# Loading the degree row for the mesh MLP in two parts, the first issued ahead of the edge stage

A Trainium2 kernel in raw Bass, reviewed for correctness before it was run.

## The reference

~~~python
import numpy as np
import jax
import jax.numpy as jnp
def _softmax(x, axis=-1):
    return jax.nn.softmax(x, axis=axis)
def _gelu(x):
    return jax.nn.gelu(x, approximate=True)
def _silu(x):
    return jax.nn.silu(x)
def _sigmoid(x):
    return jax.nn.sigmoid(x)
def _layernorm(x, axis=-1, eps=1e-05):
    m = jnp.mean(x, axis=axis, keepdims=True)
    v = jnp.var(x, axis=axis, keepdims=True)
    return (x - m) / jnp.sqrt(v + eps)
def _scatter_add(tgt, idx, src, axis=0):
    return tgt.at[idx].add(src)
def _segment_sum(src, seg, n):
    return jax.ops.segment_sum(src, seg, n)
kernel_name = 'mk_gnn_resnorm_d4_gnn_r16_b71bc1'
def setup_inputs(seed: int=0):
    np.random.seed(seed)
    _w = jnp.asarray
    def _rec_inputs():
        import jax
        import jax.numpy as jnp
        _gk = jax.random.key(seed)
        x = -0.0003713 + 1 * jax.random.normal(jax.random.fold_in(_gk, 1), (6250, 128), jnp.float32)
        _s = jax.random.randint(jax.random.fold_in(_gk, 2), (50000,), 0, 6250, jnp.int32)
        _d = jax.random.randint(jax.random.fold_in(_gk, 3), (50000,), 0, 6250, jnp.int32)
        _loop = jnp.arange(6250, dtype=jnp.int32)
        src = jnp.concatenate([_s, _d, _loop])
        dst = jnp.concatenate([_d, _s, _loop])
        _o = jnp.argsort(dst, stable=True)
        src = src[_o]
        dst = dst[_o]
        return (x, src, dst)
    x, src, dst = _rec_inputs()
    def _L0_gnn_setup():
        import jax, jax.numpy as jnp
        import numpy as np
        N = 6250
        E = 37500
        D_IN = 128
        D = 128
        L = 3
        def gru_cell(m, h, w_ih, w_hh, b_ih, b_hh):
            gi = m @ w_ih.T + b_ih
            gh = h @ w_hh.T + b_hh
            ir, iz, inn = jnp.split(gi, 3, axis=-1)
            hr, hz, hn = jnp.split(gh, 3, axis=-1)
            r = jax.nn.sigmoid(ir + hr)
            z = jax.nn.sigmoid(iz + hz)
            n = jnp.tanh(inn + r * hn)
            return (1.0 - z) * n + z * h
        key = jax.random.key(seed)
        ks = jax.random.split(key, 10)
        s = 1.0 / np.sqrt(D)
        x = jax.random.normal(ks[0], (N, D_IN), dtype=jnp.float32)
        edge_index = jax.random.randint(ks[1], (2, E), 0, N, dtype=jnp.int64)
        lin_w = jax.random.normal(ks[2], (D, D_IN), dtype=jnp.float32) * (1.0 / np.sqrt(D_IN))
        lin_b = jnp.zeros((D,), dtype=jnp.float32)
        weight = jax.random.normal(ks[3], (L, D, D), dtype=jnp.float32) * s
        w_ih = jax.random.normal(ks[4], (3 * D, D), dtype=jnp.float32) * s
        w_hh = jax.random.normal(ks[5], (3 * D, D), dtype=jnp.float32) * s
        b_ih = jnp.zeros((3 * D,), dtype=jnp.float32)
        b_hh = jnp.zeros((3 * D,), dtype=jnp.float32)
        return {'x': x, 'lin_w': lin_w, 'lin_b': lin_b, 'weight': weight, 'w_ih': w_ih, 'w_hh': w_hh, 'b_ih': b_ih, 'b_hh': b_hh, 'edge_index': edge_index}
    _L0_gnn_all = _L0_gnn_setup()
    _L0_gnn_in = {k: v for k, v in _L0_gnn_all.items() if k in ('lin_w', 'lin_b', 'weight', 'w_ih', 'w_hh', 'b_ih', 'b_hh')}
    del _L0_gnn_all
    def _L1_gnn_setup():
        import jax, jax.numpy as jnp
        import numpy as np
        N, M, E = (3125, 6250, 50000)
        F_IN, F_OUT = (128, 128)
        BN_EPS = 1e-05
        key = jax.random.key(seed)
        ks = jax.random.split(key, 7)
        x = jax.random.normal(ks[0], (N, F_IN), dtype=jnp.float32)
        row = jax.random.randint(ks[1], (E,), 0, N)
        col = jax.random.randint(ks[2], (E,), 0, M)
        hyperedge_index = jnp.stack([row, col]).astype(jnp.int32)
        hyperedge_weight = jax.random.uniform(ks[3], (M,), dtype=jnp.float32) + 0.5
        W = jax.random.normal(ks[4], (F_IN, F_OUT), dtype=jnp.float32) / np.sqrt(F_IN)
        b = jax.random.normal(ks[5], (F_OUT,), dtype=jnp.float32) * 0.02
        gamma = jnp.ones((F_OUT,), dtype=jnp.float32)
        beta = jnp.zeros((F_OUT,), dtype=jnp.float32)
        return {'x': x, 'hyperedge_index': hyperedge_index, 'hyperedge_weight': hyperedge_weight, 'W': W, 'b': b, 'gamma': gamma, 'beta': beta}
    _L1_gnn_all = _L1_gnn_setup()
    _L1_gnn_in = {k: v for k, v in _L1_gnn_all.items() if k in ('hyperedge_weight', 'W', 'b', 'gamma', 'beta')}
    del _L1_gnn_all
    def _L2_gnn_setup():
        import jax, jax.numpy as jnp
        import numpy as np
        N_NODES = 6250
        D_IN = 128
        D_OUT = 128
        N_EDGES = 100000
        BN_EPS = 1e-05
        def _glorot(key, fan_in, fan_out):
            limit = np.sqrt(6.0 / (fan_in + fan_out))
            return jax.random.uniform(key, (fan_in, fan_out), jnp.float32, -limit, limit)
        key = jax.random.key(seed)
        k_x, k_e, k0, k1, k2 = jax.random.split(key, 5)
        x = jax.random.normal(k_x, (N_NODES, D_IN), jnp.float32)
        edge_index = jax.random.randint(k_e, (2, N_EDGES), 0, N_NODES, jnp.int64)
        return {'x': x, 'edge_index': edge_index, 'kernel': _glorot(k0, D_IN, D_OUT), 'kernel1': _glorot(k1, D_IN, D_IN), 'kernel2': _glorot(k2, D_IN, D_IN), 'gamma': jnp.ones((D_IN,), jnp.float32), 'beta': jnp.zeros((D_IN,), jnp.float32)}
    _L2_gnn_all = _L2_gnn_setup()
    _L2_gnn_in = {k: v for k, v in _L2_gnn_all.items() if k in ('kernel', 'kernel1', 'kernel2', 'gamma', 'beta')}
    del _L2_gnn_all
    def _L3_gnn_setup():
        import jax, jax.numpy as jnp
        import numpy as np
        N_NODES = 3125
        N_EDGES = 50000
        D = 128
        def _mlp(h, W1, b1, W2, b2):
            return jax.nn.relu(h @ W1 + b1) @ W2 + b2
        key = jax.random.key(seed)
        ks = jax.random.split(key, 6)
        s = 0.05
        x = jax.random.normal(ks[0], (N_NODES, D), dtype=jnp.float32)
        edge_index = jax.random.randint(ks[1], (2, N_EDGES), 0, N_NODES, dtype=jnp.int64)
        We1 = jax.random.normal(ks[2], (2 * D, D), dtype=jnp.float32) * s
        be1 = jnp.zeros((D,), dtype=jnp.float32)
        We2 = jax.random.normal(ks[3], (D, D), dtype=jnp.float32) * s
        be2 = jnp.zeros((D,), dtype=jnp.float32)
        Wn1 = jax.random.normal(ks[4], (2 * D, D), dtype=jnp.float32) * s
        bn1 = jnp.zeros((D,), dtype=jnp.float32)
        Wn2 = jax.random.normal(ks[5], (D, D), dtype=jnp.float32) * s
        bn2 = jnp.zeros((D,), dtype=jnp.float32)
        return {'x': x, 'edge_index': edge_index, 'We1': We1, 'be1': be1, 'We2': We2, 'be2': be2, 'Wn1': Wn1, 'bn1': bn1, 'Wn2': Wn2, 'bn2': bn2}
    _L3_gnn_all = _L3_gnn_setup()
    _L3_gnn_in = {k: v for k, v in _L3_gnn_all.items() if k in ('We1', 'be1', 'We2', 'be2', 'Wn1', 'bn1', 'Wn2', 'bn2')}
    del _L3_gnn_all
    return {'x': x, 'src': src, 'dst': dst, 'L0_gnn_lin_w': _L0_gnn_in['lin_w'], 'L0_gnn_lin_b': _L0_gnn_in['lin_b'], 'L0_gnn_weight': _L0_gnn_in['weight'], 'L0_gnn_w_ih': _L0_gnn_in['w_ih'], 'L0_gnn_w_hh': _L0_gnn_in['w_hh'], 'L0_gnn_b_ih': _L0_gnn_in['b_ih'], 'L0_gnn_b_hh': _L0_gnn_in['b_hh'], 'L1_gnn_hyperedge_weight': _L1_gnn_in['hyperedge_weight'], 'L1_gnn_W': _L1_gnn_in['W'], 'L1_gnn_b': _L1_gnn_in['b'], 'L1_gnn_gamma': _L1_gnn_in['gamma'], 'L1_gnn_beta': _L1_gnn_in['beta'], 'L2_gnn_kernel': _L2_gnn_in['kernel'], 'L2_gnn_kernel1': _L2_gnn_in['kernel1'], 'L2_gnn_kernel2': _L2_gnn_in['kernel2'], 'L2_gnn_gamma': _L2_gnn_in['gamma'], 'L2_gnn_beta': _L2_gnn_in['beta'], 'L3_gnn_We1': _L3_gnn_in['We1'], 'L3_gnn_be1': _L3_gnn_in['be1'], 'L3_gnn_We2': _L3_gnn_in['We2'], 'L3_gnn_be2': _L3_gnn_in['be2'], 'L3_gnn_Wn1': _L3_gnn_in['Wn1'], 'L3_gnn_bn1': _L3_gnn_in['bn1'], 'L3_gnn_Wn2': _L3_gnn_in['Wn2'], 'L3_gnn_bn2': _L3_gnn_in['bn2']}
def reference(x, src, dst, L0_gnn_lin_w, L0_gnn_lin_b, L0_gnn_weight, L0_gnn_w_ih, L0_gnn_w_hh, L0_gnn_b_ih, L0_gnn_b_hh, L1_gnn_hyperedge_weight, L1_gnn_W, L1_gnn_b, L1_gnn_gamma, L1_gnn_beta, L2_gnn_kernel, L2_gnn_kernel1, L2_gnn_kernel2, L2_gnn_gamma, L2_gnn_beta, L3_gnn_We1, L3_gnn_be1, L3_gnn_We2, L3_gnn_be2, L3_gnn_Wn1, L3_gnn_bn1, L3_gnn_Wn2, L3_gnn_bn2):
    import jax
    import jax.numpy as jnp
    def _L0_gnn_ref(x, lin_w, lin_b, weight, w_ih, w_hh, b_ih, b_hh, edge_index):
        import jax, jax.numpy as jnp
        import numpy as np
        N = 6250
        E = 37500
        D_IN = 128
        D = 128
        L = 3
        def gru_cell(m, h, w_ih, w_hh, b_ih, b_hh):
            gi = m @ w_ih.T + b_ih
            gh = h @ w_hh.T + b_hh
            ir, iz, inn = jnp.split(gi, 3, axis=-1)
            hr, hz, hn = jnp.split(gh, 3, axis=-1)
            r = jax.nn.sigmoid(ir + hr)
            z = jax.nn.sigmoid(iz + hz)
            n = jnp.tanh(inn + r * hn)
            return (1.0 - z) * n + z * h
        h = x @ lin_w.T + lin_b
        src, dst = (edge_index[0], edge_index[1])
        n_nodes = h.shape[0]
        for i in range(weight.shape[0]):
            m = h @ weight[i]
            agg = jax.ops.segment_sum(m[src], dst, num_segments=n_nodes)
            h = gru_cell(agg, h, w_ih, w_hh, b_ih, b_hh)
        return h
    def _L1_gnn_ref(x, hyperedge_index, hyperedge_weight, W, b, gamma, beta):
        import jax, jax.numpy as jnp
        import numpy as np
        N, M, E = (3125, 6250, 50000)
        F_IN, F_OUT = (128, 128)
        BN_EPS = 1e-05
        row = hyperedge_index[0]
        col = hyperedge_index[1]
        num_nodes = x.shape[0]
        num_edges = hyperedge_weight.shape[0]
        h = x @ W
        D = jax.ops.segment_sum(hyperedge_weight[col], row, num_segments=num_nodes)
        D_inv = jnp.where(D > 0, 1.0 / D, 0.0)
        B = jax.ops.segment_sum(jnp.ones_like(col, dtype=h.dtype), col, num_segments=num_edges)
        B_inv = jnp.where(B > 0, 1.0 / B, 0.0)
        e_feat = B_inv[:, None] * jax.ops.segment_sum(h[row], col, num_segments=num_edges)
        out = D_inv[:, None] * jax.ops.segment_sum(e_feat[col], row, num_segments=num_nodes)
        out = out + b
        mean = out.mean(axis=0)
        var = out.var(axis=0)
        out = gamma * (out - mean) * jax.lax.rsqrt(var + BN_EPS) + beta
        return jax.nn.relu(out)
    def _L2_gnn_ref(x, edge_index, kernel, kernel1, kernel2, gamma, beta):
        import jax, jax.numpy as jnp
        import numpy as np
        N_NODES = 6250
        D_IN = 128
        D_OUT = 128
        N_EDGES = 100000
        BN_EPS = 1e-05
        def _glorot(key, fan_in, fan_out):
            limit = np.sqrt(6.0 / (fan_in + fan_out))
            return jax.random.uniform(key, (fan_in, fan_out), jnp.float32, -limit, limit)
        N = x.shape[0]
        mean = jnp.mean(x, axis=0)
        var = jnp.var(x, axis=0)
        xn = (x - mean) * jax.lax.rsqrt(var + BN_EPS) * gamma + beta
        mapped = xn @ kernel
        s1 = jnp.tanh(jnp.sum(xn @ kernel1 * xn, axis=1))
        s2 = jnp.tanh(jnp.sum(xn @ kernel2 * xn, axis=1))
        src, dst = (edge_index[0], edge_index[1])
        e = jax.nn.leaky_relu(s1[src] + s2[dst], negative_slope=0.01)
        emax = jax.ops.segment_max(e, src, num_segments=N)
        emax = jnp.where(jnp.isfinite(emax), emax, 0.0)
        ee = jnp.exp(e - emax[src])
        denom = jax.ops.segment_sum(ee, src, num_segments=N)
        attn = ee / jnp.maximum(denom[src], 1e-16)
        out = jax.ops.segment_sum(attn[:, None] * mapped[dst], src, num_segments=N)
        return jax.nn.relu(out)
    def _L3_gnn_ref(x, edge_index, We1, be1, We2, be2, Wn1, bn1, Wn2, bn2):
        import jax, jax.numpy as jnp
        import numpy as np
        N_NODES = 3125
        N_EDGES = 50000
        D = 128
        def _mlp(h, W1, b1, W2, b2):
            return jax.nn.relu(h @ W1 + b1) @ W2 + b2
        src = edge_index[0]
        dst = edge_index[1]
        e_in = jnp.concatenate([x[src], x[dst]], axis=-1)
        edge_new = _mlp(e_in, We1, be1, We2, be2)
        agg = jax.ops.segment_sum(edge_new, dst, num_segments=x.shape[0])
        mesh_new = _mlp(jnp.concatenate([x, agg], axis=-1), Wn1, bn1, Wn2, bn2)
        return x + mesh_new
    edge_index = jnp.stack([src, dst])
    x = _layernorm(x + _L0_gnn_ref(x, L0_gnn_lin_w, L0_gnn_lin_b, L0_gnn_weight, L0_gnn_w_ih, L0_gnn_w_hh, L0_gnn_b_ih, L0_gnn_b_hh, edge_index), axis=-1)
    x = _layernorm(x + _L1_gnn_ref(x, edge_index, L1_gnn_hyperedge_weight, L1_gnn_W, L1_gnn_b, L1_gnn_gamma, L1_gnn_beta), axis=-1)
    x = _layernorm(x + _L2_gnn_ref(x, edge_index, L2_gnn_kernel, L2_gnn_kernel1, L2_gnn_kernel2, L2_gnn_gamma, L2_gnn_beta), axis=-1)
    x = _layernorm(x + _L3_gnn_ref(x, edge_index, L3_gnn_We1, L3_gnn_be1, L3_gnn_We2, L3_gnn_be2, L3_gnn_Wn1, L3_gnn_bn1, L3_gnn_Wn2, L3_gnn_bn2), axis=-1)
    return x
_drawn_inputs = setup_inputs
def setup_inputs(seed=0):
    import zlib
    import numpy as np
    out = dict(_drawn_inputs(seed))
    spreads = {'L0_gnn_lin_b': (0.0, 0.1),
     'L0_gnn_b_ih': (0.0, 0.1),
     'L0_gnn_b_hh': (0.0, 0.1),
     'L1_gnn_gamma': (1.0, 0.2),
     'L1_gnn_beta': (0.0, 0.1),
     'L2_gnn_gamma': (1.0, 0.2),
     'L2_gnn_beta': (0.0, 0.1),
     'L3_gnn_be1': (0.0, 0.1),
     'L3_gnn_be2': (0.0, 0.1),
     'L3_gnn_bn1': (0.0, 0.506),
     'L3_gnn_bn2': (0.0, 0.1)}
    factors = {'L1_gnn_b': 8.0, 'L2_gnn_kernel1': 8.0}
    for name, (base, spread) in spreads.items():
        noise = np.random.default_rng([zlib.crc32(name.encode()), seed]).standard_normal(out[name].shape)
        drawn = base * np.exp(spread * noise) if base else spread * noise
        out[name] = jnp.asarray(drawn.astype(out[name].dtype))
    for name, factor in factors.items():
        out[name] = (out[name] * factor).astype(out[name].dtype)
    return out
~~~

## The kernel before

This version passed the check below.

Parts that the change does not touch are left out, as marked.

~~~python
import math
from contextlib import ExitStack
import concourse.bass as bass
from concourse import mybir
F32 = mybir.dt.float32
F32R = mybir.dt.float32r
F16 = mybir.dt.float16
BF16 = mybir.dt.bfloat16
I32 = mybir.dt.int32
I16 = mybir.dt.int16
U8 = mybir.dt.uint8
ALU = mybir.AluOpType
ACT = mybir.ActivationFunctionType
AX_X = mybir.AxisListType.X
P = 128
N = 6250
E = 106250
NB = (N + P - 1) // P
NBP = 52
NP = NBP * P
CB = 2
CN = CB * P
NODE_ITERS = NP // (2 * CN)
NC = 2 * NODE_ITERS
EC = 832
E_FULL = E // EC
CH = 8
T = -(-((E + NB * (P - 1)) // P) // (2 * CH)) * 2 * CH
CHUNKS = T // CH
HOT = 4
PEELED = 4
EDGE_LOOPS = (CHUNKS - PEELED) // HOT - 1
TP = T + 2 * CH
assert TP == -(-T // P) * P
W = 132
SC = 16
EDGE_TILES = P * EC // P
PAD_NODE = NB * P
NODE_BITS = 13
TG = -(-T // P)
MASKB = 128
ST = 250
NST = N // ST
EPS = 1e-5
GRU_LAYERS = 3
RUN = 289
HALO = RUN - 1
EXT = NB * P
EXT_BLOCKS = NBP - NB
assert (E - 1) // RUN <= NP - EXT
GROUPS = 13
GW = NP // GROUPS
KT = 4
TURNS = NBP // KT
TW = KT * GW
ROW = NBP * GW
CELLS = GROUPS * P * ROW
assert CELLS % GW == 0 and CELLS & (1 << 17) - 1 == 0 and P * EC < 1 << 17
RING = 4
SL = 8
SLW = EC // SL
SLE = P * SLW
SHIFTS = 12
TRIES = HALO // SHIFTS
BACK = [min(SLW, HALO - d * SLW) for d in range(-(-HALO // SLW))]
assert HALO % SHIFTS == 0 and TRIES % 4 == 0 and RUN > SLW and SL * SLE == P * EC
ZEROED = [(GROUPS - 1, 0, 1), (2, 3, 4, 5), (6, 7, 8, 9, 10, 11)]
PASS_TURNS = GROUPS * TURNS
AW = P + 2
RELAID = 2
KEPT = SL - RELAID
PIECES = []
for reach in (10, 11, 12):
    PIECES.append(-(-(E * GW * reach // N + (-256 if reach == 12 else 256)) // P) - KEPT * SLW - sum(PIECES))
PIECES.append(RELAID * SLW - sum(PIECES))
assert min(PIECES) > 8
SCATTER_ORDER = (0, 1, 3, 2)
UNITS = [SLW] * KEPT + [PIECES[k] for k in SCATTER_ORDER]
FIRST_ORDER = list(range(GROUPS - 2)) + [GROUPS - 1]
FIRST_LAST = GROUPS - 2
EXT_FROM = len(FIRST_ORDER) * TURNS
LAST_FROM = EXT_FROM + len(FIRST_ORDER)
FIRST_TURNS = LAST_FROM + TURNS
LOOPED = 4
ATT_STEPS = 6
BEHIND = 4
EDGE_PASS = 6
NORM_LAG = 5
REAL_CHUNKS = -(-N // CN)
VECTORS = 14
LOW = 12
DX = EXT_BLOCKS * P
class Count:
    def __init__(self, sem, base):
        self.sem, self.base = sem, base
def wait(eng, sem, value):
    if isinstance(value, int) and value <= 0:
        return
    if isinstance(sem, Count):
        eng.wait_ge(sem.sem, value + sem.base)
    else:
        eng.wait_ge(sem, value)
def turns(eng, count, body, peeled=1):
    for i in range(peeled):
        body(i)
    with eng.Fori(peeled, count) as i:
        body(i)
def gnn(nc, d):
    ctx = ExitStack()
    with ctx:
        def sb(name, shape, dt=F32):
            return ctx.enter_context(nc.sbuf_tensor(name, shape, dt))
        def sem(name):
            return ctx.enter_context(nc.semaphore(name))
        def dram(name, shape, dt=F32):
            return nc.dram_tensor(name, shape, dt, kind="Internal").ap()
        def sb_as(name, other, shape, dt=F32):
            with nc.sbuf_tensor(other, [shape[0], math.prod(shape[1:])], F32R) as t:
                pass
            return t, sb(name, shape, dt)
        lower_r, x_nm = sb_as("x_nm", "lower_r", [P, NBP, P])
        lower_late, x_fm = sb_as("x_fm", "lower_late", [P, NP])
        acc = sb("acc", [P, NBP * W])
        stage_r, stage = sb_as("stage", "stage_r", [P, NBP * W])
        tiles_r, big = sb_as("big", "tiles_r", [P, 2 * NP])
        gather_idx = sb("gather_idx", [P, TP], I32)
        local = sb("local", [P, TP])
# ... lines 128 to 155 left out
        st6 = sb("st6", [P, 2, CB, 6])
        row0 = sb("row0", [1, P])
        ext_f = sb("ext_f", [P, 40 + 3 * SL])
        ext_i = sb("ext_i", [P, 24 + 2 * SL], I32)
# ... lines 160 to 165 left out
        ps = ctx.enter_context(nc.psum_tensor("ps", [P, 8, 512], F32))
        acc_nm = acc[:, :].rearrange("p (b w) -> p b w", w=W)
        stage_nm = stage[:, :].rearrange("p (b w) -> p b w", w=W)
        stage_rows = stage[:, 0:NP].rearrange("p (b f) -> p b f", f=P)
        upper_rows = stage_r[:, 0:NP].rearrange("p (b f) -> p b f", f=P)
        lower_rows = lower_r[:, :].rearrange("p (b f) -> p b f", f=P)
# ... lines 172 to 181 left out
        edge_a = [acc[:, k * S8:(k + 1) * S8] for k in range(8)]
        edge_b = [big[:, k * S8:(k + 1) * S8] for k in range(6)]
        packed, dst_s, src_s, int_a = [edge_a[k][:, 0:EC].bitcast(I32) for k in range(4)]
        bins = edge_a[6][:, 0:EC]
# ... lines 186 to 188 left out
        KEYS = SLW + HALO
        keyx = stage[:, NBP * W - SL * KEYS:NBP * W].rearrange("p (s c) -> p s c", s=SL)
        spill = big[:, 6 * S8:6 * S8 + HALO]
        assert 6 * S8 + HALO <= NP
        tail = NP + 14 * CN
        EQ_W = SHIFTS * SLW
        eq = [big[:, tail + k * EQ_W // 2:tail + (k + 1) * EQ_W // 2].bitcast(BF16)[:, 0:SHIFTS * SLW]
              .rearrange("p (m c) -> p m c", c=SLW) for k in range(4)]
        assert SHIFTS * SLW <= EQ_W
        h = tail + 4 * (EQ_W // 2)
        count_b, base = big[:, h:h + MASKB], big[:, h + MASKB:h + 2 * MASKB]
        tiny = big[:, h + 2 * MASKB:h + 2 * MASKB + 24]
        tiny_i = big[:, h + 2 * MASKB + 24:h + 2 * MASKB + 32].bitcast(I32)
        assert h + 2 * MASKB + 32 <= 2 * NP and EQ_W % 2 == 0
        diag = scan[:, 0:MASKB]
        def slabs(t):
# ... lines 205 to 212 left out
        extra_n, extra = edge_b[4][:, 0:EC], edge_b[5][:, 0:EC]
        tile_ge = big[:, NP + 6 * CN:NP + 6 * CN + TP]
        pair_rows, pair_a, pair_b = [acc[:, 4 * EC + k * TP:4 * EC + (k + 1) * TP].bitcast(I32)
                                     .rearrange("p (g e) -> p g e", g=TG) for k in range(3)]
        pair_f = big[:, NP + 6 * CN + TP:NP + 6 * CN + 2 * TP].rearrange("p (g e) -> p g e", g=TG)
        pair_src = big[:, tail + TP:tail + 2 * TP].rearrange("p (g e) -> p g e", g=TG)
        blk0_h = big[:, tail:tail + EC // 2].bitcast(F16)
        mask_h = [edge_b[2 + s][:, 0:EC // 2].bitcast(F16) for s in range(2)]
        assert 4 * EC + 3 * TP <= NBP * W and 6 * CN + 2 * TP <= 14 * CN and 2 * TP <= 4 * (EQ_W // 2)
        hot_low, hot_block = onehot[:, 0:EXT_BLOCKS, :], onehot[:, EXT_BLOCKS:2 * EXT_BLOCKS, 0:NBP]
        pair_idx = sb("pair_idx", [P, TG], I32)
        pair_blk = sb("pair_blk", [P, TG])
        flag = sb("flag", [P, 1], I32)
        real_block = sb("real_block", [P, 1])
        raw_w = stage[:, 0:10 * P].rearrange("p (m f) -> p m f", f=P)
        tr_w = stage[:, 10 * P:16 * P].rearrange("p (m f) -> p m f", f=P)
        carry_row = stage[0:1, 16 * P:16 * P + SL * P + 1]
        carry_in = stage[0:1, 16 * P + SL * P + 1:16 * P + SL * P + 1 + 4 * P]
        assert 16 * P + SL * P + 1 + 4 * P <= NBP * W - SL * KEYS
        extra_to, first_dst, extras, extra_base, extra_ends, last_dst = [slab_f[:, k, :] for k in range(6)]
        fwd = onehot[:, 0:2 * len(BACK), :]
        back = onehot[:, 2 * len(BACK):4 * len(BACK), :]
        limits, many = group_f[0:1, 0, 0:GROUPS - 1], group_f[0:1, 1, 0:GROUPS - 1]
        assert 4 * len(BACK) <= 2 * CH
        rows_flat = rows[:, :, :].rearrange("p t w -> p (t w)")
        onehot_flat = onehot[:, :, :].rearrange("p t e -> p (t e)")
        zeros_h = rows_flat.bitcast(F16)[:, 0:TW]
        zeros_b = rows_flat.bitcast(BF16)[:, 0:GW]
        tile32 = [big[:, s * TW:(s + 1) * TW] for s in range(3)] + [rows_flat[:, 0:TW]]
        tile_r = [tiles_r[:, s * TW:(s + 1) * TW] for s in range(3)] + [rows_r[:, 0:TW]]
        raw_on = [onehot_flat.bitcast(F16)[:, s * TW:(s + 1) * TW] for s in range(2)]
        raw_big = raw_on + [big[:, tail + s * TW // 2:tail + (s + 1) * TW // 2].bitcast(F16) for s in range(2)]
        att_rows = x_fm[:, TW:TW + KT * P]
        raw_att = raw_on + [x_fm[:, s * TW // 2:(s + 1) * TW // 2].bitcast(F16) for s in range(2)]
        assert 3 * TW <= NP and 2 * CH * W >= TW and tail + TW <= 2 * NP
        ext_cut = big[:, NP:NP + DX]
        flips = [ps[:, 2 * q:2 * q + 2, :].rearrange("p b f -> p (b f)").bitcast(F16)
                 .rearrange("p (j m c) -> p j m c", j=KT, m=KT) for q in range(2)]
        turned = [big[:, at:at + TW // 2].bitcast(F16).rearrange("p (j m c) -> p j m c", j=KT, m=KT)
                  for at in [tail - (3 - s) * TW // 2 for s in range(3)] + [tail + TW]]
        assert tail - 3 * TW // 2 >= NP + DX and tail + 3 * TW // 2 <= 2 * NP and len(turned) == RING
        weight_sums = degree[:, :, :].rearrange("p t k -> p (t k)")[:, 0:GROUPS * NBP]
        weights_at = NP + DX
        weights_of = [big[:, weights_at + k * GW:weights_at + (k + 1) * GW] for k in range(2)]
        weighed_to = [big[:, at:at + GW] for at in [weights_at + k * GW for k in range(2, 2 + RING)] + [tail + TW, tail + TW + GW]]
        assert weights_at + (2 + RING) * GW <= tail and tail + TW + 2 * GW <= 2 * NP
        edges = dram("edges", (P * EC, 1), I32)
        hyper_row = dram("hyper_row", (NP, 1))
# ... lines 261 to 267 left out
        local_rows = dram("local_rows", (TP, P))
        degree_row = dram("degree_row", (NP, 1))
        stage_end = sem("stage_end")
        boundary = {}
# ... lines 272 to 282 left out
        targets_landed = [S(f"targets_landed{k}") for k in range(2)]
        half_landed = [S(f"half_landed{k}") for k in range(2 * HOT)]
        turned_stored = [S(f"turned_stored{s}") for s in range(RING)]
        weights_landed = [Count(S(f"turned_stored{s}"), 16 * -(-(FIRST_TURNS - s) // RING)) for s in range(2)]
        def weights_before(p, s):
            return (p - 1) * ((GROUPS + 1 - s) // 2)
        TURNED = ["_h0x", 0, 1, 2, "_hp", "_hy", "_hr", "_x2", "_x3"]
        CUT = ["_h0x", "_x3"]
        def F(name, tag):
            return Count(S(name), NC * (CUT if name == "cut" else TURNED).index(tag))
        moves = {"rz_ready": NC, "nh_ready": NC, "r_ready": NC, "z_ready": NC, "n_ready": NC, "n_in": NC,
                 "h_ready": NC, "h_kept": NC, "gru_upper": NC, "gru_copied": NC}
        def Q(name, p):
            return Count(S(name), moves[name] * p)
        MODES = ["fm", "fm", "fm", "fm", "fm", "att"]
        WEIGHED = {1: ((0, 3), (0,)), 2: ((1,), (1, 3)), 3: ((2,), (2,))}
        def upper(out, value):
            return nc.vector.tensor_scalar(out.bitcast(I32), value.bitcast(I32), LOW, LOW, ALU.logical_shift_right,
                                           ALU.logical_shift_left)
        def rest(out, value, cut):
            return nc.vector.tensor_tensor(out, value, cut, ALU.subtract)
        def cslice(c):
            return bass.ds(c * CN, CN)
        def bslice(c):
            return bass.ds(c * CB, CB)
        LIN_B, B_R, B_Z, B_IN, B_HN, HY_B, HY_G, HY_BE, AT_G, AT_BE, N1_B, SCALE, SHIFT = range(13)
        E2_B, MINUS_ONE, PLACE, EPS_COL = 17, 18, 20, 21
        def col(j):
            return cols[:, j:j + 1]
        ring_ohT = stage[:, 0:2 * CH * P].rearrange("p (t e) -> p t e", e=P)
        ring_e = stage[:, 2 * CH * P:4 * CH * P].rearrange("p (t e) -> p t e", e=P)
        targets = [stage[:, (4 + k) * CH * P:(5 + k) * CH * P] for k in range(2)]
        assert 6 * CH * P <= NBP * W and HOT * CH * P <= NP and HOT * CH <= 2 * SC
        row_ring = [big[:, NP + k * CH * P:NP + (k + 1) * CH * P].rearrange("p (t f) -> p t f", f=P) for k in range(HOT)]
        hot_ring = [onehot[:, k * CH:(k + 1) * CH, :] for k in range(2)] + \
            [rows_flat[:, k * CH * P:(k + 1) * CH * P].rearrange("p (t e) -> p t e", e=P) for k in range(2)]
        r_rows = big[:, NP:2 * NP]
        q_nm = big[:, 0:NP]
        block_regs = {}
        def tile_blocks(eng, c, which="block"):
            if (eng, which) not in block_regs:
                block_regs[eng, which] = [eng.alloc_register(f"{which}{u}") for u in range(CH)]
            eng.load(block_regs[eng, which], block_of[0:1, bass.ds(CH * c, CH)])
            return [eng.snap(r, min_val=0, max_val=NB - 1) for r in block_regs[eng, which]]
        def groups(w):
            per = 512 // w
            return [(g, range(g * per, min((g + 1) * per, CH))) for g in range(-(-CH // per))]
        def psum_sum(h, u, w):
            per = 512 // w
            return ps[:, h * -(-CH // per) + u // per, (u % per) * w:(u % per + 1) * w]
        def turns_before(p):
            return PASS_TURNS * p + (len(FIRST_ORDER) if p else 0)
        def groups_before(p):
            return GROUPS * p + (len(FIRST_ORDER) if p else 0)
        def first_pass(eng, body):
            for n, g in enumerate(FIRST_ORDER):
                body(n, g, FIRST_ORDER[n - 1], TURNS * n, 0)
        def first_pass_ext(eng, body):
            for n, g in enumerate(FIRST_ORDER):
                body(n, g, FIRST_ORDER[n - 1], EXT_FROM + n, 0)
        def matrix(eng, p, body):
            before = turns_before(p)
            body(0, GROUPS - 1, before, 0)
            def groups_of(i):
                for n in range(LOOPED):
                    body(1 + n, LOOPED * i + n, before + TURNS * (1 + n), i)
            turns(eng, (GROUPS - 1) // LOOPED, groups_of)
        STEP = LOOPED * TURNS
        def lower_of(p):
            return lower_rows if p < GRU_LAYERS else lower_late_rows
# ... lines 353 to 371 left out
        ALL, HEAD, REST = (0, KT), (0, 1), (1, KT)
# ... lines 373 to 434 left out
        def first_pe(pe):
            def products(out, s, k, m, start, stop):
                tile = tile_r[s][:, m * GW:m * GW + out.shape[1]]
                nc.tensor.matmul(out, upper_rows[:, k, :], tile, start=start, stop=False, skip_group_check=True)
                return nc.tensor.matmul(out, lower_rows[:, k, :], tile, start=False, stop=stop, skip_group_check=True)
            def turn_over(turn, more, blocks):
                wait(pe, S("cast_dve"), turn - 1 + more)
# ... lines 442 to 858 left out
        def norm_dve(n, dve, beside=None):
# ... lines 860 to 866 left out
            def body(i):
# ... lines 868 to 872 left out
                if beside:
                    beside(i)
            turns(dve, NODE_ITERS, body, peeled=2 if beside else 1)
        def norm_act(n, act, beside=None):
            act.wait_ge(S("norm_var"), n + 1)
            nc.scalar.activation(small[:, 1, :], small[:, 0, :], ACT.Sqrt).then_inc(S("norm_std"), 1)
            act.wait_ge(S("norm_cols"), n + 1)
            def body(i):
# ... lines 881 to 885 left out
                if beside:
                    beside(i)
            turns(act, NODE_ITERS, body)
        def safe_inverse_dve(dve, of):
            one = chain(dve)
# ... lines 891 to 917 left out
        NORMS = 3
        out_mv, out_deviated, out_cols = Count(S("norm_var"), NORMS), Count(S("norm_std"), NORMS), Count(S("norm_cols"), NORMS)
        out_rows = Count(S("act_normed"), NODE_ITERS * CB * NORMS)
        def real_blocks(c):
            return range(c * CB, min((c + 1) * CB, NB))
        def vec(ap):
            return ap.rearrange("(p a) -> p a", a=1)
        def tmp(j, s):
            return big[:, NP + (2 * j + s) * CN:NP + (2 * j + s + 1) * CN]
        def tmp_acc(j, s):
            return acc[:, (2 * j + s) * CN:(2 * j + s + 1) * CN]
# ... lines 929 to 936 left out
        def _(sp):
# ... lines 938 to 1013 left out
            for ap, src in ((w_att[:, 0:P], d["L2_gnn_kernel"]), (w_att[:, P:2 * P], d["L2_gnn_kernel1"]),
                            (w_att[:, 2 * P:3 * P], d["L2_gnn_kernel2"]),
                            (w_e1[:, 0:P], d["L3_gnn_We1"][0:P, :]), (w_e1[:, P:2 * P], d["L3_gnn_We1"][P:2 * P, :]),
                            (w_e2, d["L3_gnn_We2"]), (w_n1[:, 0:P], d["L3_gnn_Wn1"][0:P, :]),
                            (w_n1[:, P:2 * P], d["L3_gnn_Wn1"][P:2 * P, :]), (w_n2, d["L3_gnn_Wn2"]),
                            (be1_rows, d["L3_gnn_be1"].rearrange("(a n) -> a n", a=1).to_broadcast([P, P]))):
                sp.dma_start(ap, src).then_inc(S("sp_moved"), 16)
            sp.wait_ge(S("sp_moved"), 16 * 10)
            end_stage(sp, nc.sync)
            matrix_sp(3, sp)
            end_stage(sp, nc.sync)
            sp.wait_ge(S("degree_ready"), 1)
            sp.dma_start(degree_row.rearrange("(b p) a -> p (b a)", p=P), small[:, 4, :],
                         allow_slow_non_contiguous=True).then_inc(S("sp_moved"), 16)
            sp.wait_ge(S("sp_moved"), 16 * 11)
            end_stage(sp, nc.sync)
            matrix_sp(4, sp)
            end_stage(sp, nc.sync)
            end_stage(sp, nc.sync)
            end_stage(sp, nc.sync)
            end_stage(sp, nc.sync)
            end_stage(sp, nc.sync)
            matrix_sp(5, sp)
            end_stage(sp, nc.sync)
            sp.dma_start(bn2_rows, d["L3_gnn_bn2"].rearrange("(a n) -> a n", a=1).to_broadcast([P, P]))\
                .then_inc(S("sp_moved"), 16)
            sp.wait_ge(S("sp_moved"), 16 * 12)
            end_stage(sp, nc.sync)
            def edge_out(i):
                sp.wait_ge(S("p_staged"), 2 * i + 2)
                sp.dma_start(table[bass.ds(i * 2 * CN, 2 * CN), :].rearrange("(b p) f -> p b f", p=P),
                             stage_rows[:, bass.ds(i * 2 * CB, 2 * CB), :]).then_inc(S("sp_moved"), 16)
            turns(sp, NODE_ITERS, edge_out)
            sp.wait_ge(S("sp_moved"), 16 * (12 + NODE_ITERS))
            end_stage(sp, nc.sync)
            edge_sp(sp)
            end_stage(sp, nc.sync)
            sp.dma_start(stage[0:1, 0:NP], degree_row.rearrange("(a n) o -> a (n o)", a=1)).then_inc(S("sp_moved"), 16)
            full = NB - 1
            for n in range(full // (2 * CB)):
                wait(sp, out_rows, (n + 1) * 2 * CB)
                sp.dma_start(d["out"][n * 2 * CN:(n + 1) * 2 * CN, :].rearrange("(b p) f -> p b f", p=P),
                             x_nm[:, n * 2 * CB:(n + 1) * 2 * CB, :]).then_inc(S("out_stored"), 16)
            wait(sp, out_rows, NB)
            sp.dma_start(d["out"][full * P:N, :], x_nm[0:N - full * P, full, :]).then_inc(S("out_stored"), 16)
            sp.wait_ge(S("out_stored"), 16 * (full // (2 * CB) + 1))
            end_stage(sp, nc.sync)
        @block.gpsimd
        def _(pool):
            step = Steps(pool, "const_steps", 0)
            step(nc.gpsimd.memset(ident[:, :], 0.0))
            shifts = [(out, n, base_at) for far in range(1, len(BACK) + 1)
                      for out, n, base_at in ((back, far - 1, far), (back, len(BACK) + far - 1, far - P),
                                              (fwd, far - 1, -far), (fwd, len(BACK) + far - 1, P - far))]
            def shifted(out, n, base_at):
                return nc.gpsimd.affine_select(out=out[:, n, :], in_=ident[:, :], compare_op=ALU.not_equal, fill=1.0,
                                               base=base_at, pattern=[[-1, P]], channel_multiplier=1)
            for of in shifts[0:2]:
                step(shifted(*of))
            step(nc.gpsimd.memset(ones[:, :], 1.0))
            step(nc.gpsimd.memset(rows[:, :, :], 0.0))
            step(nc.gpsimd.iota(slabs(ee), pattern=[[SLE, SL], [1, SLW]], base=0, channel_multiplier=SLW,
                                allow_small_or_imprecise_dtypes=True))
            pool.sem_inc(S("consts"), 1)
            for of in shifts[2:]:
                step(shifted(*of))
            step(nc.gpsimd.affine_select(out=ident[:, :], in_=ident[:, :], compare_op=ALU.not_equal, fill=1.0,
                                         base=0, pattern=[[-1, P]], channel_multiplier=1))
            step(nc.gpsimd.tensor_copy(ident_h[:, :], ident[:, :]))
            step(nc.gpsimd.tensor_copy(ident_c[:, :], ident[:, :]))
            step(nc.gpsimd.iota(limits, pattern=[[GW, GROUPS - 1]], base=GW, channel_multiplier=0,
# ... lines 1085 to 1180 left out
        def _(act):
# ... lines 1182 to 1202 left out
            def h0_fm(c, s):
# ... lines 1204 to 1206 left out
                act.wait_ge(S("h0_ready"), c + 1)
                nc.scalar.copy(x_fm[:, cslice(c)], tmp(2, s)).then_inc(S("h0_kept"), 1)
            def h0_flipped(c, s):
                wait(act, F("flip_done", "_h0x"), c + 1)
                wait(act, S("h0_product"), c - 1)
                nc.scalar.copy(tmp(1, s), tslot(s)).then_inc(S("flip_taken"), 1)
            def h0(i):
                for s in range(2):
# ... lines 1215 to 1220 left out
                    if not known or c >= 2:
                        h0_fm(c - 2, s)
            turns(act, NODE_ITERS, h0, peeled=2)
            h0_flipped(NC - 1, 1)
            h0_fm(NC - 2, 0)
            h0_fm(NC - 1, 1)
            end_stage(act, nc.scalar)
            for p in range(GRU_LAYERS):
                matrix_act(p, act) if p else first_act(act)
                end_stage(act, nc.scalar)
                def keep(c, s, p=p):
                    wait(act, Q("h_ready", p), c + 1)
                    nc.scalar.copy(x_fm[:, cslice(c)], tmp(6, s)).then_inc(Q("h_kept", p).sem, 1)
                def keep_upper(c, s, p=p):
                    wait(act, Q("gru_upper", p), c + 1)
                    nc.scalar.copy(upper_rows[:, bslice(c), :].rearrange("p b f -> p (b f)"), tmp(7, s)
                                   ).then_inc(Q("gru_copied", p).sem, 1)
                def gates_all(i, p=p):
                    for s in range(2):
# ... lines 1240 to 1247 left out
                        if p < GRU_LAYERS - 1 and (not isinstance(i, int) or c >= 2):
                            keep(c - 2, s)
                            if not isinstance(i, int) or c >= 3:
                                keep_upper(c - 3, 1 - s)
                turns(act, NODE_ITERS, gates_all, peeled=2)
                if p < GRU_LAYERS - 1:
                    keep(NC - 2, 0)
# ... lines 1255 to 1259 left out
            norm_act(0, act)
            for i in range(NODE_ITERS):
                wait(act, Q("gru_upper", 2), i + 1)
                nc.scalar.copy(upper_rows[:, i * 2 * CB:(i + 1) * 2 * CB, :].rearrange("p b f -> p (b f)"),
                               big[:, NP + i % 2 * 4 * P:NP + (i % 2 + 1) * 4 * P]).then_inc(Q("gru_copied", 2).sem, 1)
            end_stage(act, nc.scalar)
            matrix_act(3, act)
# ... lines 1267 to 1279 left out
            def hyper_upper(c, s):
                act.wait_ge(S("split_rest"), c + 1)
                nc.scalar.copy(upper_rows[:, bslice(c), :].rearrange("p b f -> p (b f)"), tmp(1, s)
                               ).then_inc(S("split_upper"), 1)
            turns(act, NODE_ITERS, hyper_scale)
            hyper_upper(NC - 1, 1)
            end_stage(act, nc.scalar)
            matrix_act(4, act)
            end_stage(act, nc.scalar)
            def product_out(c, s):
                act.wait_ge(S("hy_product"), c + 1)
                nc.scalar.activation(big[:, cslice(c)], ps[:, s, 0:CN], ACT.Identity, bias=col(HY_B))\
                    .then_inc(S("hy_out"), 1)
            for c in range(2):
# ... lines 1294 to 1309 left out
            def x2_kept(c, s):
                wait(act, F("flip_done", "_x2"), c + 1)
                nc.scalar.copy(x_fm[:, cslice(c)], tslot(s)).then_inc(S("flip_taken"), 1)
            def x2_last(i):
                if not (isinstance(i, int) and i == 0):
# ... lines 1315 to 1321 left out
            def exponentials(c, s):
                act.wait_ge(S("act_sc"), 2 * c + 2)
                nc.scalar.activation(stage_nm[:, bslice(c), P], small[:, 4, bslice(c)], ACT.Exp, scale=0.01)
                nc.scalar.activation(stage_nm[:, bslice(c), P + 1], small[:, 4, bslice(c)], ACT.Exp, scale=0.99)\
                    .then_inc(S("score_cols"), 1)
                nc.scalar.activation(r_rows[:, cslice(c)], tmp_acc(3, s), ACT.Exp, scale=0.99).then_inc(S("act_exp"), 1)
                act.wait_ge(S("score_cols"), c + 1)
                for b in range(CB):
# ... lines 1330 to 1395 left out
        def _(pe):
# ... lines 1397 to 1432 left out
            def halo(n):
                pe.wait_ge(S("key_ready"), 1 if n == 0 else 2)
                wait(pe, S("halo_kept"), n - 1)
                for k, w in enumerate(BACK):
                    out = ps[:, n % 2, k * SLW:k * SLW + w]
                    last = nc.tensor.matmul(out, fwd[:, k, :], keyx[:, n, 0:w], start=True, stop=n == SL - 1)
                    if n < SL - 1:
                        last = nc.tensor.matmul(out, fwd[:, len(BACK) + k, :], keyx[:, n + 1, 0:w], start=False, stop=True)
                last.then_inc(S("halo_given"), 1)
            def extra_sums(lo, hi, asked):
# ... lines 1443 to 1451 left out
            def added(bank, of, stationary, moving):
                return nc.tensor.matmul(ps[:, bank, of], stationary, moving, start=False, stop=True,
                                        skip_group_check=True)
            for n in range(SL):
# ... lines 1456 to 1506 left out
            def h0(i):
                for s in range(2):
# ... lines 1509 to 1512 left out
                    if not (isinstance(i, int) and i == 0):
                        h0_rows(c - 2, s)
            turns(pe, NODE_ITERS, h0, peeled=2)
            h0_product(NC - 1, 1)
            h0_rows(NC - 2, 0)
# ... lines 1518 to 1544 left out
            for p in range(GRU_LAYERS):
# ... lines 1546 to 1549 left out
                def gru(i, p=p):
                    for s in range(2):
                        c = 2 * i + s
                        wait(pe, Q("z_ready", p), c - 1)
                        for j in range(2):
                            nc.tensor.matmul(ps[:, s, j * CN:(j + 1) * CN], w_comb[:, p, j * P:(j + 1) * P],
                                             acc[:, cslice(c)], start=True, stop=False)
                            last = nc.tensor.matmul(ps[:, s, j * CN:(j + 1) * CN], w_hh[:, j * P:(j + 1) * P],
                                                    x_fm[:, cslice(c)], start=False, stop=True)
                        last.then_inc(Q("rz_ready", p).sem, 1)
                        wait(pe, Q("n_in", p), c - 1)
                        nc.tensor.matmul(ps[:, 2 + s, 0:CN], w_comb[:, p, 2 * P:3 * P], acc[:, cslice(c)],
                                         start=True, stop=True)
                        nc.tensor.matmul(ps[:, 2 + s, CN:2 * CN], w_hh[:, 2 * P:3 * P], x_fm[:, cslice(c)],
                                         start=True, stop=True).then_inc(Q("nh_ready", p).sem, 1)
                        if not isinstance(i, int) or c >= 2:
                            flip_new(c - 2, s)
                turns(pe, NODE_ITERS, gru, peeled=2)
                flip_new(NC - 2, 0)
                flip_new(NC - 1, 1)
# ... lines 1570 to 1592 left out
            def hyper_product(i):
                for s in range(2):
# ... lines 1595 to 1599 left out
                    if not (isinstance(c, int) and c == 0):
                        product(c - 1, 1 - s)
            turns(pe, NODE_ITERS, hyper_product)
            product(NC - 1, 1)
            end_stage(pe, nc.tensor)
            def hyper_rows(i):
                for s in range(2):
                    c = 2 * i + s
                    flip_pe("_hr", pe, tmp(0, s), c, s, S("hy_relu"))
            turns(pe, NODE_ITERS, hyper_rows)
            end_stage(pe, nc.tensor)
            for c in range(NC):
# ... lines 1612 to 1625 left out
            def scores(i):
                for s in range(2):
# ... lines 1628 to 1639 left out
                                                tmp_acc(0, s)[:, b * P:(b + 1) * P],
                                                w_att[:, 0:P], start=True, stop=True)
                    last.then_inc(S("mapped"), 1)
            turns(pe, NODE_ITERS, scores)
            score_sums(NC - 1, 1)
            end_stage(pe, nc.tensor)
            matrix_pe(5, pe)
            end_stage(pe, nc.tensor)
            nc.tensor.transpose(ps[:, 0, 0:P], w_e2, ident[:, :]).then_inc(S("e2_flipped"), 1)
            pe.wait_ge(S("e2_copied"), 1)
            nc.tensor.matmul(ps[:, 1, 0:P], tmp(0, 0)[:, 0:P], w_n1[:, P:2 * P], start=True, stop=True)
            nc.tensor.matmul(ps[0:1, 1, P:2 * P], col(E2_B), w_n1[:, P:2 * P], start=True, stop=True)\
                .then_inc(S("e2_flipped"), 1)
            end_stage(pe, nc.tensor)
            def halves(c, s):
                wait(pe, F("flip_taken", "_x3"), c + 1)
                wait(pe, S("p_staged"), c - 1)
                wait(pe, S("q_taken"), c - 1)
                for b in range(CB):
                    last = nc.tensor.matmul(ps[:, s, b * CN:(b + 1) * CN], tmp(1, s)[:, b * P:(b + 1) * P],
                                            w_e1, start=True, stop=True)
                last.then_inc(S("pq_ready"), 1)
            def edge_halves(i):
                for s in range(2):
                    c = 2 * i + s
                    flip_pe("_x3", pe, tmp(0, s), c, s, F("cut", "_x3"))
                    if not (isinstance(c, int) and c == 0):
                        halves(c - 1, 1 - s)
            turns(pe, NODE_ITERS, edge_halves)
            halves(NC - 1, 1)
            end_stage(pe, nc.tensor)
            edge_pe(pe)
            end_stage(pe, nc.tensor)
            pe.wait_ge(S("sp_moved"), 16 * (13 + NODE_ITERS))
            def mesh_out(c, s):
                pe.wait_ge(S("hid_copied"), c + 1)
                wait(pe, S("mesh_added"), c - 1)
                for b in range(len(real_blocks(c))):
                    last = nc.tensor.matmul(ps[:, 4 + s, b * P:(b + 1) * P], tmp(1, s)[:, b * P:(b + 1) * P], w_n2,
                                            start=True, stop=True)
                last.then_inc(S("mesh_ready"), 1)
            for c in range(REAL_CHUNKS):
                s = c % 2
                wait(pe, S("hid_copied"), c - 1)
                nc.tensor.matmul(ps[:, 2 + s, 0:CN], w_n1[:, 0:P], x_fm[:, cslice(c)], start=True, stop=False)
                nc.tensor.matmul(ps[:, 2 + s, 0:CN], w_e2, acc[:, cslice(c)], start=False, stop=False)
                nc.tensor.matmul(ps[:, 2 + s, 0:CN], row0[0:1, 0:P], stage[0:1, cslice(c)], start=False, stop=True)\
                    .then_inc(S("hid_ready"), 1)
                if c > 0:
                    mesh_out(c - 1, 1 - s)
            mesh_out(REAL_CHUNKS - 1, (REAL_CHUNKS - 1) % 2)
            end_stage(pe, nc.tensor)
        @block.vector
        def _(dve):
            for view in (dst_s, src_s):
                nc.vector.memset(view[:, slab(SL - 1)], PAD_NODE).then_inc(S("padded"), 1)
            nc.vector.memset(x_nm[:, NB - 1:NBP, :], 0.0).then_inc(S("padded"), 1)
            step = chain(dve)
            nc.vector.memset(ones_row, 1.0)
            nc.vector.memset(small[:, :, :], 0.0)
            nc.vector.memset(cols[:, MINUS_ONE:MINUS_ONE + 1], -1.0)
            nc.vector.memset(cols[:, EPS_COL:EPS_COL + 1], EPS)
            nc.vector.memset(carry_row[:, 0:1], 0.0)
            nc.vector.memset(tiny, 0.0)
            step(nc.vector.memset(count_b, 0.0))
            def steps_up(step, asked):
                step(nc.vector.tensor_copy(last_dst, slabs(dst_s)[:, :, SLW - 1]))
                dve.sem_inc(asked, 1)
                step(nc.vector.tensor_copy(first_dst, slabs(dst_s)[:, :, 0]))
                step(nc.vector.tensor_tensor(slabs(prod)[:, :, 1:], slabs(dst_s)[:, :, 1:], slabs(dst_s)[:, :, 0:SLW - 1],
                                             ALU.subtract))
            def steps_at_edges(step):
                step(nc.vector.tensor_tensor(slabs(prod)[:, :, 0], first_dst, ps[:, 3, 0:SL], ALU.subtract))
            def run_starts(step):
                step(nc.vector.scalar_tensor_tensor(prod, prod, 0.0, ee, ALU.not_equal, ALU.mult))
                step(nc.vector.tensor_tensor_scan(scan, ones_row, prod, 0.0, ALU.mult, ALU.max))
            dve.wait_ge(S("edges_in"), 64)
            steps_up(step, S("sums_asked"))
            dve.wait_ge(S("sums_given"), 1)
            steps_at_edges(step)
# ... lines 1720 to 2106 left out
            def node_scaled(c, s):
                wait(dve, F("flip_done", "_hy"), c + 1)
                wait(dve, S("hy_product"), c - 1)
                nc.vector.tensor_tensor(tmp(1, s), acc[:, cslice(c)], ps[:, 4 + s, 0:CN], ALU.mult).then_inc(S("flip_taken"), 1)
            def node_scale(i):
                for s in range(2):
# ... lines 2113 to 2233 left out
_INS = ["x", "src", "dst", "L0_gnn_lin_w", "L0_gnn_lin_b", "L0_gnn_weight", "L0_gnn_w_ih", "L0_gnn_w_hh",
# ... lines 2235 to 2238 left out
def kernel(**inputs):
# ... lines 2240 to 2244 left out
    d = {name: nc.dram_tensor(name, a.shape, mybir.dt.from_np(a.dtype), kind="ExternalInput").ap()
         for name, a in arrays.items()}
    d["out"] = nc.dram_tensor("out", (N, P), F32, kind="ExternalOutput").ap()
# ... lines 2248 to 2250 left out
~~~

## The change

The last stage adds a rank-one degree term to the hidden layer of the node MLP, and its matmul reads the degree row from partition 0 of SBUF. The whole row used to be loaded after the edge stage, so the tensor engine stood waiting for that DMA before its first matmul. The first ten chunks of the row now go into an unused end of `big` while the edge stage runs. The remaining chunks go into `stage` afterwards, and each chunk waits only for the part it reads.

~~~diff
--- before.py
+++ after.py
@@ -85,8 +85,9 @@
 ATT_STEPS = 6
 BEHIND = 4
 EDGE_PASS = 6
 NORM_LAG = 5
+DEGREES_EARLY = 10
 REAL_CHUNKS = -(-N // CN)
 VECTORS = 14
 LOW = 12
 DX = EXT_BLOCKS * P
@@ -315,8 +316,10 @@
         assert 6 * CH * P <= NBP * W and HOT * CH * P <= NP and HOT * CH <= 2 * SC
         row_ring = [big[:, NP + k * CH * P:NP + (k + 1) * CH * P].rearrange("p (t f) -> p t f", f=P) for k in range(HOT)]
         hot_ring = [onehot[:, k * CH:(k + 1) * CH, :] for k in range(2)] + \
             [rows_flat[:, k * CH * P:(k + 1) * CH * P].rearrange("p (t e) -> p t e", e=P) for k in range(2)]
+        early_degrees = big[0:1, 2 * NP - DEGREES_EARLY * CN:2 * NP]
+        assert HOT * CH * P + DEGREES_EARLY * CN <= NP
         r_rows = big[:, NP:2 * NP]
         q_nm = big[:, 0:NP]
         block_regs = {}
         def tile_blocks(eng, c, which="block"):
@@ -1045,11 +1048,14 @@
                              stage_rows[:, bass.ds(i * 2 * CB, 2 * CB), :]).then_inc(S("sp_moved"), 16)
             turns(sp, NODE_ITERS, edge_out)
             sp.wait_ge(S("sp_moved"), 16 * (12 + NODE_ITERS))
             end_stage(sp, nc.sync)
+            sp.dma_start(early_degrees, degree_row[0:DEGREES_EARLY * CN, :].rearrange("(a n) o -> a (n o)", a=1)
+                         ).then_inc(S("sp_moved"), 16)
             edge_sp(sp)
             end_stage(sp, nc.sync)
-            sp.dma_start(stage[0:1, 0:NP], degree_row.rearrange("(a n) o -> a (n o)", a=1)).then_inc(S("sp_moved"), 16)
+            sp.dma_start(stage[0:1, DEGREES_EARLY * CN:NP], degree_row[DEGREES_EARLY * CN:NP, :].rearrange("(a n) o -> a (n o)", a=1)
+                         ).then_inc(S("sp_moved"), 16)
             full = NB - 1
             for n in range(full // (2 * CB)):
                 wait(sp, out_rows, (n + 1) * 2 * CB)
                 sp.dma_start(d["out"][n * 2 * CN:(n + 1) * 2 * CN, :].rearrange("(b p) f -> p b f", p=P),
@@ -1669,9 +1675,8 @@
             halves(NC - 1, 1)
             end_stage(pe, nc.tensor)
             edge_pe(pe)
             end_stage(pe, nc.tensor)
-            pe.wait_ge(S("sp_moved"), 16 * (13 + NODE_ITERS))
             def mesh_out(c, s):
                 pe.wait_ge(S("hid_copied"), c + 1)
                 wait(pe, S("mesh_added"), c - 1)
                 for b in range(len(real_blocks(c))):
@@ -1682,9 +1687,12 @@
                 s = c % 2
                 wait(pe, S("hid_copied"), c - 1)
                 nc.tensor.matmul(ps[:, 2 + s, 0:CN], w_n1[:, 0:P], x_fm[:, cslice(c)], start=True, stop=False)
                 nc.tensor.matmul(ps[:, 2 + s, 0:CN], w_e2, acc[:, cslice(c)], start=False, stop=False)
-                nc.tensor.matmul(ps[:, 2 + s, 0:CN], row0[0:1, 0:P], stage[0:1, cslice(c)], start=False, stop=True)\
+                early = c < DEGREES_EARLY
+                degrees = early_degrees[:, c * CN:(c + 1) * CN] if early else stage[0:1, c * CN:(c + 1) * CN]
+                pe.wait_ge(S("sp_moved"), 16 * ((13 if early else 14) + NODE_ITERS))
+                nc.tensor.matmul(ps[:, 2 + s, 0:CN], row0[0:1, 0:P], degrees, start=False, stop=True)\
                     .then_inc(S("hid_ready"), 1)
                 if c > 0:
                     mesh_out(c - 1, 1 - s)
             mesh_out(REAL_CHUNKS - 1, (REAL_CHUNKS - 1) % 2)
~~~

## The check

The check is the build for the chip, then a run in the instruction-level simulator with its race detector on. The run must end, and the outputs must be finite and agree with the reference within bounds. The ways it can end:

A. it passes
B. a data race: two accesses to the same memory (SBUF, PSUM or DRAM) that nothing orders, a PSUM bank conflict among them
C. a semaphore race: a wait that different increments can meet, or an increment or clear that is not ordered with a wait and can change what the wait sees
D. deadlock or hang: instructions wait on each other for ever, whether the build finds the cycle, the simulator stops, or the run times out
E. NaN or inf turns up in an output or on the way
F. wrong values: finite, but they differ from the reference by more than the check allows
G. a read of memory that was never written or still holds another tile's data, or an access out of bounds
H. the build refuses the kernel: no space, an operand or instruction that the hardware rules do not allow, or a check of the builder such as low-precision accumulation
I. the chip stops the program with an error

## The review, before the run

**Space for `early_degrees`.** NP = 52·128 = 6656 and CN = 256. The view is `big[0:1, 10752:13312]`. `row_ring` covers 6656 to 10752 (HOT·CH·P = 4096), and `q_nm` covers 0 to 6656. The new assert holds with equality: 4096 + 2560 = 6656. `tmp(j, s)` reaches 10752 only for j ≥ 8, and the highest j visible is 7. `r_rows` spans the region but belongs to the attention stage, which a stage end separates from this one. The edge body is not shown. Unless it touches the upper end of `big`, nothing overlaps.

**`stage`.** The edge stage uses it for `ring_ohT`, `ring_e` and `targets`. The late DMA still follows `end_stage(sp, nc.sync)`. It now writes columns 2560 to 6656. Chunks 10 to 24 read 2560 to 6400, so every byte read is written. Chunks 0 to 9 read exactly the 2560 early columns.

**Shapes and operands.** Both DMA sides are `[1, 2560]` or `[1, 4096]` fp32. The matmul operands `row0[0:1, 0:P]` and `degrees` both start at partition 0. The accumulation group in `ps[:, 2 + s, 0:CN]` is unchanged; only a wait now stands inside it.

**Hang.** SP issues the late DMA before its `out_rows` waits, so neither PE wait depends on PE's own progress. Both counts are reachable.

**Counts on `sp_moved`.** NODE_ITERS = 6656/512 = 13.
- Before the edge stage SP waits for 16·(12+13) = 400, so everything earlier has landed.
- The old code waited for 16·26 after its single post-edge DMA, so `edge_sp` adds nothing.
- Now the early DMA takes the count to 416 and the late one to 432.
- PE waits for 416 in chunks 0 to 9 and for 432 from chunk 10.

**The doubtful place: who can supply the 416.** SP issues the early DMA, runs `edge_sp(sp)`, passes `end_stage`, and issues the late DMA on the same semaphore. No visible line has SP or another engine wait for 416 in between. Stage ends elsewhere are preceded by an explicit `sp.wait_ge(S("sp_moved"), ...)`, which suggests that `end_stage` does not cover outstanding DMAs.

From 400, the late DMA's 16 increments alone reach 416, and so does any mixture of the two. The wait `16 * ((13 if early else 14) + NODE_ITERS)` therefore does not prove that `early_degrees` has landed.

The Trainium skill's page "DMA: Bandwidth & Descriptors" says that DMAs from one issuing engine do not complete in FIFO order. It also says that two in-flight DMAs sharing a semaphore can satisfy a partial wait before the first has landed. The long edge stage makes this improbable in time, but elapsed time is not an ordering edge.

The other visible `sp_moved` waits ask for the total of everything issued: 160, 176, 192 and 400. The ring transfers have semaphores of their own for each slot (`half_landed{k}`, `targets_landed{k}`, `turned_stored{s}`). This is the first visible wait for part of the sum with a later increment possibly in flight. A detector that asks which increments can meet a wait should object to the 416 wait. The 432 wait is sound, since it needs both.

A separate semaphore for the early DMA would close this. So would `sp.wait_ge(S("sp_moved"), 16 * (13 + NODE_ITERS))` before SP issues the late DMA.

**Numerics.** The values and the order of accumulation are the same as before.

**Least trusted:** the PE wait for 416 on `sp_moved`. What remains open is whether the detector treats DMAs of one queue as ordered, and whether the hidden `edge_sp` or `end_stage` waits for the early load.

Chances: A 25%, B 8%, C 60%, D 1%, E 1%, F 1%, G 2%, H 2%, I 0%.

Forecast: C.

## The result

The version failed with a semaphore race.

~~~text
SemaphoreRace: PE (I-31090) waits for semaphore $145 sp_moved >= 416, which can be met by SP (I-4270) (incremented it to 416) and also by SP (I-4342) (incremented it to 432): on hardware the wait may pass after either.
~~~

## The repair

A later version passed the same check. Against the failing version:

~~~diff
--- before.py
+++ after.py
@@ -1047,18 +1047,19 @@
                 sp.dma_start(table[bass.ds(i * 2 * CN, 2 * CN), :].rearrange("(b p) f -> p b f", p=P),
                              stage_rows[:, bass.ds(i * 2 * CB, 2 * CB), :]).then_inc(S("sp_moved"), 16)
             turns(sp, NODE_ITERS, edge_out)
             sp.wait_ge(S("sp_moved"), 16 * (12 + NODE_ITERS))
             end_stage(sp, nc.sync)
             sp.dma_start(early_degrees, degree_row[0:DEGREES_EARLY * CN, :].rearrange("(a n) o -> a (n o)", a=1)
                          ).then_inc(S("sp_moved"), 16)
             edge_sp(sp)
             end_stage(sp, nc.sync)
+            sp.wait_ge(S("sp_moved"), 16 * (13 + NODE_ITERS))
             sp.dma_start(stage[0:1, DEGREES_EARLY * CN:NP], degree_row[DEGREES_EARLY * CN:NP, :].rearrange("(a n) o -> a (n o)", a=1)
                          ).then_inc(S("sp_moved"), 16)
             full = NB - 1
             for n in range(full // (2 * CB)):
                 wait(sp, out_rows, (n + 1) * 2 * CB)
                 sp.dma_start(d["out"][n * 2 * CN:(n + 1) * 2 * CN, :].rearrange("(b p) f -> p b f", p=P),
                              x_nm[:, n * 2 * CB:(n + 1) * 2 * CB, :]).then_inc(S("out_stored"), 16)
             wait(sp, out_rows, NB)
             sp.dma_start(d["out"][full * P:N, :], x_nm[0:N - full * P, full, :]).then_inc(S("out_stored"), 16)
~~~

## Why

The fault lies in two DMAs that share `sp_moved` with nothing ordering the second after the completion of the first, and in a wait for only part of their sum.

With NODE_ITERS = 6656/512 = 13, the events on the semaphore are these:

1. SP passes `sp.wait_ge(S("sp_moved"), 16 * (12 + NODE_ITERS))`, which is 400. Everything issued before has landed.
2. SP issues the load into `early_degrees`, worth 16.
3. SP runs `edge_sp(sp)` and `end_stage(sp, nc.sync)`.
4. SP issues the load into `stage[0:1, DEGREES_EARLY * CN:NP]`, worth 16 on the same semaphore.
5. PE, in its last stage, reaches `pe.wait_ge(S("sp_moved"), 16 * ((13 if early else 14) + NODE_ITERS))`. For c = 0 to 9 that asks for 416, and for c = 10 to 24 it asks for 432.

If the early load completes first, it moves the count to 416 and the late one moves it to 432. These are the two increments the message names: SP (I-4270) to 416 and SP (I-4342) to 432. By step 4 SP has issued the early load, and no line shown has it wait for the completion. The late load's 16 can therefore also lift the count from 400 to 416, alone or mixed with the early load's. The 416 wait by itself then does not show that `early_degrees` is complete. Being issued earlier on the same engine is not an order of completion, and the checker did not take it for one.

The wait for 432 is sound, because it needs both loads. The version before was sound for the same reason. It had one load after the edge stage, and its wait for `16 * (13 + NODE_ITERS)` asked for the whole sum.

The repair shown is a single line on SP, placed between the second `end_stage` and the late load: `sp.wait_ge(S("sp_moved"), 16 * (13 + NODE_ITERS))`. At that point only the early load can have raised the count above 400, so this wait has one possible source. Once it passes, the early load has landed, and only then can the late load add anything. When PE sees 416 or more, the first 16 above 400 must be the early load's.

That cures the ordering and does not merely silence the check. The PE waits, the split of the row and the buffers are unchanged in the repair, so they did not have to change once SP waited before the late load. The later version passed the same check.

The wait should cost little, since the early load has the whole edge stage in which to land. That cost is not run. A separate semaphore for the early load would also give each wait one source; that is not run either.

Three things are not settled. Instruction I-31090 is one of the ten PE waits for 416, and the message does not say which chunk it belongs to. The bodies of `edge_sp` and `end_stage` are left out, but the message shows that nothing in them ordered the two increments in the checker's view. The failing run reports no read of stale data, only that the wait could pass after either increment.

## On a chip

By the count on `sp_moved` alone it could do harm: if the early load were still unfinished, the late load's increments could satisfy the 416 wait, and the matmul could read old bytes as degrees and give wrong values without an error. The Trainium skill's page "DMA: Bandwidth & Descriptors" rules out FIFO completion per issuing engine and reports stale reads on trn2 when two DMAs in flight share a semaphore. With the whole edge stage between the two loads it should be rare at most, but that is an inference, and no chip run of this kernel is shown.

## The review in hindsight

The forecast of C was right, and the cause was named as the tool reports it. The deciding step was the count: 400 established before the early load, 416 and 432 after the two loads, and then "From 400, the late DMA's 16 increments alone reach 416". The review also searched for a wait by any engine for 416 between the two issues and found none in the visible lines.

It left open "whether the detector treats DMAs of one queue as ordered, and whether the hidden `edge_sp` or `end_stage` waits for the early load". The message answers both in effect: the checker found no order between the increments. The second of the two fixes it proposed, `sp.wait_ge(S("sp_moved"), 16 * (13 + NODE_ITERS))` ahead of the late load, is the repair that passed. No real flaw shows in the steps that led to the forecast.

## What to carry to other kernels

When one DMA on a counting semaphore is split into two, or a second is added, list for each wait every increment that may be in flight when it runs. A wait for part of the sum does not show that the earlier DMA has landed unless the later DMA cannot start until the earlier one's full count has landed, for instance because that count has been waited for; for a wait for the whole sum, check that no further increment of that semaphore can be in flight before that sum has been waited for. Issue order on one engine, and a long stage in between, do not supply that order. Wait for the whole sum, or let the later DMA start only once the earlier one's full count has been waited for, as the issuing engine does in the repair, or give each DMA in flight its own semaphore.
